# A change to a kernel

A Trainium2 kernel in raw Bass. Each change is traced through the code before it is run; then its result is given, and at the end why.

## The inputs

From the reference program:

~~~python
kernel_name = 'mk_vit_tower_cls_d1_tok_img1024_r4_720e75'
~~~

The reference program's inputs, by name, type and shape:

~~~text
x: float32 [32, 3, 96, 96]
cls_tok: float32 [1, 1, 256]
L0_tok_W: float32 [256, 768]
L0_tok_b: float32 [256]
L0_tok_pos_embd: float32 [1, 36, 256]
L0_attn_Wq: float32 [256, 256]
L0_attn_Wk: float32 [256, 256]
L0_attn_Wv: float32 [256, 256]
L0_attn_Wo: float32 [256, 256]
L0_attn_Wg1: float32 [256, 16]
L0_attn_Wg2: float32 [16, 256]
L0_attn_ln_w: float32 [256]
L0_attn_ln_b: float32 [256]
L0_ffn_gate_weight: float32 [32, 256]
L0_ffn_gate_bias: float32 [32]
L0_ffn_w_gate: float32 [32, 256, 128]
L0_ffn_w_up: float32 [32, 256, 128]
L0_ffn_w_down: float32 [32, 128, 256]
L0_ffn_shared_w_gate: float32 [256, 128]
L0_ffn_shared_w_up: float32 [256, 128]
L0_ffn_shared_w_down: float32 [128, 256]
L0_ffn_anchor_w_gate: float32 [16, 256, 64]
L0_ffn_anchor_w_up: float32 [16, 256, 64]
L0_ffn_anchor_w_down: float32 [16, 64, 256]
~~~

## The kernel

This version passes the check below. Parts that the changes do not touch are left out, as marked.

~~~python
from contextlib import ExitStack
import numpy as np
import concourse.bass as bass
from concourse import mybir
F32 = mybir.dt.float32
I32 = mybir.dt.int32
U32 = mybir.dt.uint32
ALU = mybir.AluOpType
ACT = mybir.ActivationFunctionType
AX = mybir.AxisListType
P = 128
D = 256
KC = D // P
IMAGES, PATCHES = 32, 36
SEQ = PATCHES + 1
TOKENS = IMAGES * SEQ
PC = 3 * 16 * 16 // P
HEADS, HD = 16, 16
TT = 3 * SEQ
TP = 112
TILES = [TT] * (IMAGES // 3) + [IMAGES % 3 * SEQ]
NT = len(TILES)
BLOCKS = [[0, 1, 2, 3], [4, 5, 6, 7], [8, 9, 10]]
BT = 4 * TT
EPS = 1e-5
EXPERTS, GROUPS, TOPK = 32, 4, 6
GE = EXPERTS // GROUPS
ANCHORS = 16
LISTS = EXPERTS + ANCHORS
CHOICES = TOPK + 1
ROUTED_SCALE, ANCHOR_ALPHA = 0.2, 0.1
HIDDEN, ANCHOR_HIDDEN = P, P // 2
UP_COLS, ANCHOR_UP_COLS = KC * 2 * HIDDEN, KC * 2 * ANCHOR_HIDDEN
WX, ANCHOR_WX = UP_COLS + D, ANCHOR_UP_COLS + D
W_COLS = EXPERTS * WX + ANCHORS * ANCHOR_WX
LIST_ROWS = TOKENS
DUMMY_ROW = LISTS * LIST_ROWS
ROW = D + LISTS + 1
ROUTED_TILES = (TOKENS * TOPK + EXPERTS * (P - 1)) // P
ANCHOR_TILES = (TOKENS + ANCHORS * (P - 1)) // P
XT = ROUTED_TILES + ANCHOR_TILES
CH = 4
FILL_ROW = NT * TP
SUM_ROWS = 11 * P
EARLY_COLS = 23276
PIECES = [(0, 4), (4, 7), (7, 9), (9, 10), (10, NT)]
assert FILL_ROW + P <= SUM_ROWS
TABLE_AFTER = 7
BIG = 3.0e38
assert CH == 4 and XT % CH == 0
def cols(t):
    return (t % 4) * TT
def build(nc, pt, wt, posr, brow, wqkv, wo, wg1, wg2, lnwb, gwt, gbias, sgu, sd, wx,
          ident_c, cmask_c, hmask_c, cs_c, before_c, small_c, out):
    with ExitStack() as ctx:
        def sb(name, shape, dt=F32):
            return ctx.enter_context(nc.sbuf_tensor(name, shape, dt))
        def sem(name):
            return ctx.enter_context(nc.semaphore(name))
        W = sb("W", [P, W_COLS])
        taken = [W_COLS - EARLY_COLS]
        late = [taken[0]]
        def early(shape):
            n = int(np.prod(shape))
            v = W[:, taken[0]:taken[0] + n]
            taken[0] += n
            assert taken[0] <= W_COLS
            if len(shape) == 2:
                return v.rearrange("p (a b) -> p a b", b=shape[1])
            if len(shape) == 3:
                return v.rearrange("p (a b c) -> p a b c", b=shape[1], c=shape[2])
            return v
# ... lines 73 to 105 left out
        before = sb("before", [P, P])
        ones = sb("ones", [P, P])
        small = sb("small", [P, 3 * LISTS + 16 + 2])
        iota_l, base0, tri4, pcol = (small[:, 0:LISTS], small[:, LISTS:2 * LISTS],
                                     small[:, 2 * LISTS:2 * LISTS + 16], small[:, 2 * LISTS + 16:2 * LISTS + 17])
        w_start = small[:, 2 * LISTS + 17:3 * LISTS + 17]
        h = sb("h", [P, NT, D])
        xrow = sb("xrow", [P, NT, ROW])
        xrow_i = xrow[:, :, :].bitcast(I32)
        x2T = sb("x2T", [P, KC, TOKENS])
# ... lines 116 to 133 left out
        rnk = sb("rnk", [P, LISTS])
        slot_f = sb("slot_f", [P, CHOICES])
        slot = sb("slot", [P, NT, CHOICES], I32)
        wsum = sb("wsum", [P, 2, 4])
        cnt_i = sb("cnt_i", [P, LISTS], I32)
        tabf = sb("tabf", [P, 6, LISTS])
        tcol = sb("tcol", [P, 8])
        table = sb("table", [1, 3, P], I32)
# ... lines 142 to 145 left out
        def later(n):
            v = e_sb[:, at[0]:at[0] + n]
            at[0] += n
            assert at[0] <= 2 * HEADS * TT
            return v
        G = later(4 * ROW).rearrange("p (u r) -> p u r", u=4)
        GT = later(2 * D).rearrange("p (u k s) -> p u k s", u=2, k=KC)
        S = later(2 * P).rearrange("p (u s) -> p u s", u=2)
        H = later(2 * P).rearrange("p (u s) -> p u s", u=2)
        HT = later(2 * P).rearrange("p (u s) -> p u s", u=2)
        UPW = sb("UPW", [P, 2, UP_COLS])
        Y = later(4 * D).rearrange("p (u s) -> p u s", u=4)
# ... lines 158 to 162 left out
        B = [ctx.enter_context(nc.psum_tensor(f"B{i}", [P, 512], F32)) for i in range(8)]
        rows_d = nc.dram_tensor("rows_d", [DUMMY_ROW + P, ROW], F32).ap()
        sums_d = [nc.dram_tensor(f"sums{c}_d", [SUM_ROWS, D], F32).ap() for c in range(CH)]
        ld = {n: sem(f"ld_{n}") for n in ("patch1", "patch2", "first", "consts", "rest", "lists", "late0", "late1", "late2")}
        chunk = [sem(f"chunk{c}") for c in range(PC)]
        h_emb, xn_ok, xnT_ok = sem("h_emb"), sem("xn_ok"), sem("xnT_ok")
        emb_ps, xnT_ps, qk_ps, v_ps = sem("emb_ps"), sem("xnT_ps"), sem("qk_ps"), sem("v_ps")
# ... lines 170 to 178 left out
        scat, scat_anchor, empty = sem("scat"), sem("scat_anchor"), sem("empty")
        cols_ok, table_ps, table_ok = sem("cols_ok"), sem("table_ps"), sem("table_ok")
        sgu_ps, ssilu_ok, sh_ok, shT_ps, shT_ok, sd_ps, hs_ok = (
            sem("sgu_ps"), sem("ssilu_ok"), sem("sh_ok"), sem("shT_ps"), sem("shT_ok"), sem("sd_ps"), sem("hs_ok"))
        g_ld = [sem(f"g_ld{u}") for u in range(4)]
        T_ps, gt_ok, U_ps, silu_ok, H_ok, upw_ok, D_ps, Y_ok = (
            sem("T_ps"), sem("gt_ok"), sem("U_ps"), sem("silu_ok"), sem("H_ok"), sem("upw_ok"), sem("D_ps"), sem("Y_ok"))
        added = [sem(f"added{c}") for c in range(CH)]
        meta_ok = sem("meta_ok")
        fin_ld = [(sem(f"fin_ld{q}a"), sem(f"fin_ld{q}b")) for q in range(len(PIECES))]
        fin_ok, fin_pair, out_st = sem("fin_ok"), sem("fin_pair"), sem("out_st")
        block = ctx.enter_context(nc.Block())
        def is_anchor(i, anchor):
            return i >= ROUTED_TILES if isinstance(i, int) else anchor
        def groups(eng, body):
            def straight(lo, hi):
                for i in range(lo, hi):
                    body(i, i, i >= ROUTED_TILES)
            def loop(lo, hi, anchor):
                with eng.Fori(lo // 4, hi // 4) as j:
                    for u in range(4):
                        body(4 * j + u, u + 4, anchor)
            last_routed = (ROUTED_TILES - 2) // 4 * 4
            first_anchor = -(-(ROUTED_TILES + 2) // 4) * 4
            straight(0, 4)
            loop(4, last_routed, False)
            straight(last_routed, first_anchor)
            loop(first_anchor, XT - 4, True)
            straight(XT - 4, XT)
        def entry(engine, q, i, top):
            return nc.values_load(table[0:1, q, bass.ds(i, 1)], engines=(engine,), min_val=0, max_val=top,
                                  skip_runtime_bounds_check_because="the table is computed within these bounds")
        def load_chunk(eng, c):
            eng.dma_start(w_patch[:, c, :], wt[:, c, :]).then_inc(chunk[c], 16)
            eng.dma_start(patches[:, 0, c, :], pt[:, c, 0:BT]).then_inc(chunk[c], 16)
        EMBED_BANK = [0, 1, 2, 3]
        EMBED_BANK_LATER = [7, 6, 7, 6]
        def up_bank(t):
            return B[(6 if t < 4 else 4) + t % 2]
        @block.sync
        def _(sp):
            def load_patches(b):
                n = sum(TILES[t] for t in BLOCKS[b])
                sp.dma_start(patches[:, b % 2, :, 0:n], pt[:, :, b * BT:b * BT + n]).then_inc(ld[f"patch{b}"], 16)
            for c in range(0, PC, 2):
                load_chunk(sp, c)
            for dst, src in ((posb, posr), (brow_sb, brow)):
                sp.dma_start(dst[:, :], src).then_inc(ld["first"], 16)
            for dst, src in ((ident, ident_c), (small, small_c)):
                sp.dma_start(dst[:, :], src).then_inc(ld["consts"], 16)
# ... lines 229 to 237 left out
            sp.dma_start(rows_d[0:DUMMY_ROW, :].rearrange("(l r) n -> r l n", r=LIST_ROWS)[0:P, :, :],
                         padrow[:, :].unsqueeze(1).to_broadcast([P, LISTS, ROW])).then_inc(empty, 16)
            sp.dma_start(W[:, 0:late[0]], wx[:, 0:late[0]]).then_inc(ld["lists"], 16)
            for c in range(CH):
                sp.dma_start(sums_d[c].rearrange("(a p) n -> p a n", p=P),
                             padrow[:, 0:D].unsqueeze(1).to_broadcast([P, SUM_ROWS // P, D])).then_inc(ini_d, 16)
            sp.dma_start(rows_d[DUMMY_ROW:DUMMY_ROW + P, :], padrow[:, :]).then_inc(ini_d, 16)
            sp.wait_ge(emb_ps, len(BLOCKS[0]))
            load_patches(2)
            def load_late(part):
                lo, hi = late[part], late[part + 1]
                sp.dma_start(W[:, lo:hi], wx[:, lo:hi]).then_inc(ld[f"late{part}"], 16)
# ... lines 250 to 252 left out
            load_late(1)
            sp.wait_ge(slot_ok, NT)
            load_late(2)
            sp.wait_ge(scat, 16 * NT * TOPK)
            sp.wait_ge(ini_d, 16 * (CH + 1))
            sp.wait_ge(table_ok, 1)
            def load_rows(i, u, anchor):
                if isinstance(i, int) and i == ROUTED_TILES:
                    sp.wait_ge(scat_anchor, 16 * NT)
                if not isinstance(i, int) or i >= 4:
                    sp.wait_ge(T_ps, i - 3)
                    sp.wait_ge(meta_ok, i - 3)
                else:
                    sp.wait_ge(en_ok, 4 * NT)
                row = entry(mybir.EngineType.SP, 1, i, DUMMY_ROW)
                sp.dma_start(G[:, u % 4, :], rows_d[bass.ds(row, P), :]).then_inc(g_ld[u % 4], 16)
            groups(sp, load_rows)
            sp.wait_ge(D_ps, XT)
            for q, (lo, hi) in enumerate(PIECES):
                for c in range(CH):
                    if q == 0:
                        sp.wait_ge(added[c], 16 * (XT // CH))
                    sp.dma_start(sums[:, c, lo:hi, :], sums_d[c][lo * TP:hi * TP, :]
                                 .rearrange("(t p) n -> p t n", p=TP)).then_inc(fin_ld[q][c // 2], 16)
            out_v = out.rearrange("(t p) n -> p t n", p=TP)
            for q, (lo, hi) in enumerate(PIECES):
                sp.wait_ge(fin_ok, q + 1)
                sp.dma_start(out_v[:, lo:hi, :], h[0:TP, lo:hi, :]).then_inc(out_st, 16)
            sp.wait_ge(out_st, 16 * len(PIECES))
        @block.gpsimd
        def _(pool):
            pool.memset(ones[:, :], 1.0).then_inc(ini, 1)
            pool.memset(padrow[:, 0:ROW - 1], 0.0)
            pool.iota(padrow_i[:, ROW - 1:ROW], pattern=[[0, 1]], base=FILL_ROW, channel_multiplier=1).then_inc(ini, 1)
            pool.memset(xrow[:, :, D + EXPERTS:D + LISTS], ANCHOR_ALPHA)
            pool.iota(xrow_i[:, :, ROW - 1], pattern=[[TP, NT]], base=0, channel_multiplier=1).then_inc(ini, 1)
            pool.memset(h[:, :, :], 0.0).then_inc(ini, 1)
            pool.wait_ge(ini, 4)
            pool.wait_ge(ld["rest"], 16 * 11)
            def split_heads(t):
                n = TILES[t]
                pool.wait_ge(qkT_ok, t + 1)
                if t >= 2:
                    pool.wait_ge(en_ps, 4 * (t - 1))
                for k in range(KC):
                    pool.tensor_tensor(q_heads[:, t % 2, 8 * k:8 * k + 8, 0:n],
                                       qT[:, t % 2, k, 0:n].unsqueeze(1).to_broadcast([P, 8, n]),
                                       hmask[:, :].unsqueeze(2).to_broadcast([P, 8, n]), ALU.mult).then_inc(qh_ok, 1)
            def scatter(t, choices, done):
                n = TILES[t]
                for j in choices:
                    pool.indirect_dma_start(rows_d, bass.IndirectOffsetOnAxis(ap=slot[0:n, t, j:j + 1], axis=0),
                                            xrow[0:n, t, :], None).then_inc(done, 16)
            for b, tiles in enumerate(BLOCKS):
                for t in tiles:
                    split_heads(t)
                if b == 1:
                    pool.wait_ge(empty, 16)
                if b:
                    for t in BLOCKS[b - 1]:
                        pool.wait_ge(slot_ok, t + 1)
                        scatter(t, range(TOPK), scat)
                        scatter(t, [TOPK], scat_anchor)
            for t in BLOCKS[-1]:
                pool.wait_ge(slot_ok, t + 1)
                scatter(t, range(TOPK), scat)
            for t in BLOCKS[-1]:
                scatter(t, [TOPK], scat_anchor)
            def add_rows(i, u, anchor):
                c = u % CH
                pool.wait_ge(Y_ok, i + 1)
                pool.nop(nofuse=True)
                pool.indirect_dma_start(sums_d[c], bass.IndirectOffsetOnAxis(ap=tok[:, c:c + 1], axis=0),
                                        Y[:, c, :], None, compute_op=ALU.add).then_inc(added[c], 16)
            groups(pool, add_rows)
            for q, (lo, hi) in enumerate(PIECES):
                pool.wait_ge(fin_ld[q][1], 16 * 2)
                pool.tensor_tensor(sums[:, 2, lo:hi, :], sums[:, 2, lo:hi, :], sums[:, 3, lo:hi, :],
                                   ALU.add).then_inc(fin_pair, 1)
        @block.tensor
        def _(pe):
            def out_project(t):
                n = TILES[t]
                pe.wait_ge(ynT_ok, t + 1)
                if t >= 2:
                    pe.wait_ge(h2_ok, t - 1)
                for k in range(KC):
                    m = pe.matmul(B[4 + t % 2][0:n, 0:D], ynT[:, t % 2, k, 0:n], w_o[:, k, :],
                                  start=k == 0, stop=k == KC - 1)
                m.then_inc(wo_ps, 1)
            def route(t):
                n, r = TILES[t], t * TT
                pe.wait_ge(x2T_ok, t + 1)
                if t >= 2:
                    pe.wait_ge(rt_ok, t - 1)
                for k in range(KC):
                    m = pe.matmul(B[t % 2][0:n, 0:EXPERTS], x2T[:, k, r:r + n], w_route[:, k, :],
                                  start=k == 0, stop=k == KC - 1)
                m.then_inc(rt_ps, 1)
            def rank(t):
                n, at = TILES[t], t % 4 * P
                pe.wait_ge(ch_ok, t + 1)
                pe.matmul(B[7][0:n, at:at + LISTS], before[0:n, 0:n], chosen[0:n, t % 4, :], start=True, stop=True)
                pe.matmul(B[7][:, at + LISTS:at + 2 * LISTS], ones[0:n, :], chosen[0:n, t % 4, :],
                          start=True, stop=True).then_inc(rank_ps, 1)
            def embed(t, bank):
                n, b = TILES[t], t // 4
                pe.wait_ge(ld[f"patch{b}"], 16)
                for c in range(PC):
                    m = pe.matmul(B[bank][0:n, 0:D], patches[:, b % 2, c, cols(t):cols(t) + n], w_patch[:, c, :],
                                  start=c == 0, stop=c == PC - 1)
                m.then_inc(emb_ps, 1)
            def transpose2(bank, src, n, done):
                for k in range(KC):
                    m = pe.transpose(bank[:, k * TT:k * TT + n], src[0:n, k * P:(k + 1) * P], ident[0:n, 0:n])
                m.then_inc(done, 1)
# ... lines 369 to 381 left out
            def gate(t):
                n = TILES[t]
                pe.wait_ge(g1_ok, t + 1)
                if t >= 2:
                    pe.wait_ge(gate_ok, t - 1)
                pe.matmul(B[t % 2][0:n, 0:D], g1T[:, t % 2, 0:n], w_g2[:, :], start=True, stop=True).then_inc(gate_ps, 1)
            def qk_transpose(t):
                n = TILES[t]
                pe.wait_ge(rope_ok, t + 1)
                if t >= 2:
                    pe.wait_ge(qkT_ok, t - 1)
                for k in range(2 * KC):
                    m = pe.transpose(B[2 + t % 2][:, k * TT:k * TT + n], qk[0:n, t % 4, k * P:(k + 1) * P],
                                     ident[0:n, 0:n])
                m.then_inc(qkT_ps, 1)
            def energies(t):
                n = TILES[t]
                for g in range(4):
                    i = 4 * t + g
                    if g % 2 == 0:
                        pe.wait_ge(qh_ok, 2 * t + g // 2 + 1)
                    if i >= 3:
                        pe.wait_ge(en_ok, i - 2)
                    pe.matmul(B[4 + i % 3][0:n, 0:4 * n], kT[:, t % 2, g // 2, 0:n],
                              q_heads[:, t % 2, 4 * g:4 * g + 4, 0:n],
                              start=True, stop=True).then_inc(en_ps, 1)
            def attend(t):
                n = TILES[t]
                pe.wait_ge(en_ok, 4 * t + 4)
                if t >= 2:
                    pe.wait_ge(og_ok, t - 1)
                for hd in range(HEADS):
                    m = pe.matmul(B[t % 2][0:n, hd * HD:(hd + 1) * HD], energy[0:n, t % 2, hd, 0:n],
                                  v_sb[0:n, t % 4, hd * HD:(hd + 1) * HD], start=True, stop=True)
                m.then_inc(av_ps, 1)
            def s_up(t):
                n, r = TILES[t], t * TT
                if t >= 2:
                    pe.wait_ge(sh_ok, t - 1)
                for k in range(KC):
                    m = pe.matmul(up_bank(t)[0:n, 0:D], x2T[:, k, r:r + n], w_sgu[:, k, :],
                                  start=k == 0, stop=k == KC - 1)
                m.then_inc(sgu_ps, 1)
            def s_transpose(t):
                n = TILES[t]
                pe.wait_ge(sh_ok, t + 1)
                if t >= 2:
                    pe.wait_ge(shT_ok, t - 1)
                pe.transpose(B[2 + t % 2][:, 0:n], H[0:n, t % 2, :], ident[0:n, 0:n]).then_inc(shT_ps, 1)
            def s_down(t):
                n = TILES[t]
                pe.wait_ge(shT_ok, t + 1)
                if t >= 2:
                    pe.wait_ge(hs_ok, t - 1)
                pe.matmul(B[t % 2][0:n, 0:D], HT[:, t % 2, 0:n], w_sd[:, :],
                          start=True, stop=True).then_inc(sd_ps, 1)
# ... lines 438 to 526 left out
            def table_rows():
                pe.wait_ge(cols_ok, 1)
                for q in range(3):
                    pe.matmul(B[6][0:1, q * P:(q + 1) * P], tcol[:, q:q + 1], ident[:, :], start=True, stop=True)
                pe.matmul(B[6][:, 3 * P:4 * P], ones[:, :], dups[:, :], start=True, stop=True).then_inc(table_ps, 1)
# ... lines 532 to 557 left out
            def turn_rows(i, u):
                pe.wait_ge(g_ld[u % 4], (i - u % 4) * 4 + 16)
                for k in range(KC):
                    m = pe.transpose(B[u % 2][:, k * P:(k + 1) * P], G[:, u % 4, k * P:(k + 1) * P], ident[:, :])
                m.then_inc(T_ps, 1)
            def up(i, u, anchor):
                pe.wait_ge(gt_ok, i + 1)
                pe.wait_ge(upw_ok, i + 1)
                parts = 1 if anchor else 2
                for m in range(parts):
                    for k in range(KC):
                        at = (k * parts + m) * P
                        mm = pe.matmul(B[2 + u % 2][:, m * P:(m + 1) * P], UPW[:, u % 2, at:at + P], GT[:, u % 2, k, :],
                                       start=k == 0, stop=k == KC - 1)
                mm.then_inc(U_ps, 1)
            def down(i, u, anchor):
                size, at = (ANCHOR_WX, ANCHOR_UP_COLS) if anchor else (WX, UP_COLS)
                e = entry(mybir.EngineType.PE, 0, i, W_COLS - size)
                pe.wait_ge(H_ok, i + 1)
                pe.matmul(B[6 + u % 2][:, 0:D], H[:, u % 2, :], W[:, bass.ds(e, size)][:, at:at + D],
                          start=True, stop=True).then_inc(D_ps, 1)
            def list_tile(i, u, anchor):
                up(i, u, anchor)
                if not isinstance(i, int) or i + 2 < XT:
                    turn_rows(i + 2, u + 2)
                if not isinstance(i, int) or i >= 1:
                    down(i - 1, u - 1, is_anchor(i - 1, anchor))
            turn_rows(0, 0)
            turn_rows(1, 1)
            groups(pe, list_tile)
            down(XT - 1, XT - 1, True)
        @block.scalar
        def _(act):
            for c in range(1, PC, 2):
                load_chunk(act, c)
            def gate_tanh(t):
                n = TILES[t]
                act.wait_ge(gate_ps, t + 1)
                act.activation(gate_th[0:n, t % 4, :], B[t % 2][0:n, 0:D], ACT.Tanh, scale=0.5).then_inc(gate_ok, 1)
            def copy2(dst, bank, n, s, v, done):
                act.wait_ge(s, v)
                act.copy(dst, bank[:, 0:KC * TT].rearrange("p (k t) -> p k t", k=KC)[:, :, 0:n]).then_inc(done, 1)
            def normal(dst, src, t, done):
                n = TILES[t]
                act.activation(dst, src, ACT.Identity, scale=nwt[0:n, 1, t % 4:t % 4 + 1],
                               bias=nwt[0:n, 3, t % 4:t % 4 + 1]).then_inc(done, 1)
            def s_silu(t):
                n = TILES[t]
                act.wait_ge(sgu_ps, t + 1)
                if t >= 2:
                    act.wait_ge(sh_ok, t - 1)
                act.activation(S[0:n, t % 2, :], up_bank(t)[0:n, 0:P], ACT.Silu).then_inc(ssilu_ok, 1)
            def s_copy(t):
                n = TILES[t]
                act.wait_ge(shT_ps, t + 1)
                if t >= 2:
                    act.wait_ge(sd_ps, t - 1)
                act.copy(HT[:, t % 2, 0:n], B[2 + t % 2][:, 0:n]).then_inc(shT_ok, 1)
            def qk_copy(t):
                n = TILES[t]
                act.wait_ge(qkT_ps, t + 1)
                if t >= 2:
                    act.wait_ge(en_ps, 4 * (t - 1))
                act.copy(qT[:, t % 2, :, 0:n], B[2 + t % 2][:, 0:KC * TT]
                         .rearrange("p (k t) -> p k t", k=KC)[:, :, 0:n])
                act.copy(kT[:, t % 2, :, 0:n], B[2 + t % 2][:, KC * TT:2 * KC * TT]
                         .rearrange("p (k t) -> p k t", k=KC)[:, :, 0:n]).then_inc(qkT_ok, 1)
            for b, tiles in enumerate(BLOCKS):
                t0, t1 = tiles[0], tiles[-1] + 1
                def x_copy(t):
                    copy2(xnT[:, :, cols(t):cols(t) + TILES[t]], B[2 + t % 2], TILES[t], xnT_ps, t + 1, xnT_ok)
# ... lines 629 to 653 left out
                def yn_copy(t):
                    n = TILES[t]
                    act.wait_ge(ynT_ps, t + 1)
                    if t >= 2:
                        act.wait_ge(wo_ps, t - 1)
                    for k in range(KC):
                        m = act.activation(ynT[:, t % 2, k, 0:n], B[2 + t % 2][:, k * TT:k * TT + n], ACT.Identity,
                                           scale=ln_wb[:, k, 0:1], bias=ln_wb[:, k, 1:2])
                    m.then_inc(ynT_ok, 1)
# ... lines 663 to 671 left out
                def x2_copy(t):
                    n, r = TILES[t], t * TT
                    copy2(x2T[:, :, r:r + n], B[2 + t % 2], n, x2T_ps, t + 1, x2T_ok)
# ... lines 675 to 699 left out
            s_copy(NT - 1)
            def list_weights(i, anchor):
                size = ANCHOR_WX if anchor else WX
                return W[:, bass.ds(entry(mybir.EngineType.Activation, 0, i, W_COLS - size), size)]
            def copy_up(weights, u, anchor):
                n = ANCHOR_UP_COLS if anchor else UP_COLS
                act.copy(UPW[:, u % 2, 0:n], weights[:, 0:n]).then_inc(upw_ok, 1)
            def hidden_silu(i, u, anchor):
                n = ANCHOR_HIDDEN if anchor else HIDDEN
                ahead = not isinstance(i, int) or i + 2 < XT
                if ahead:
                    weights = list_weights(i + 2, is_anchor(i + 2, anchor))
                act.wait_ge(U_ps, i + 1)
                act.activation(S[0:n, u % 2, :], B[2 + u % 2][0:n, 0:P], ACT.Silu).then_inc(silu_ok, 1)
                if ahead:
                    copy_up(weights, u + 2, is_anchor(i + 2, anchor))
                if not isinstance(i, int) or i >= 1:
                    weigh(i - 1, u - 1)
            def weigh(i, u):
                act.wait_ge(D_ps, i + 1)
                act.wait_ge(meta_ok, i + 1)
                if not isinstance(i, int) or i >= CH:
                    act.wait_ge(added[u % 4], (i - u % 4) * (16 // CH))
                act.copy(tok[:, u % 4:u % 4 + 1], tok_of[:, bass.ds(i, 1)])
                act.activation(Y[:, u % 4, :], B[6 + u % 2][:, 0:D], ACT.Copy, scale=wcol[:, bass.ds(i, 1)]).then_inc(Y_ok, 1)
            act.wait_ge(ld["lists"], 16)
            for part in range(3):
                act.wait_ge(ld[f"late{part}"], 16)
            act.wait_ge(table_ok, 1)
            copy_up(list_weights(0, False), 0, False)
            copy_up(list_weights(1, False), 1, False)
            groups(act, hidden_silu)
            weigh(XT - 1, XT - 1)
        @block.vector
        def _(dve):
            count, norms = [0], [0]
            def step(ins):
                count[0] += 1
                ins.then_inc(dchain, 1)
                dve.wait_ge(dchain, count[0])
            def stat(src, t, w=0):
                n = TILES[t]
                step(dve.bn_stats(stats[0:n, t % 4, :], src))
                step(dve.bn_aggr(mv[0:n, w, t % 4, :], stats[0:n, t % 4, :]))
            def deviations(k, eps, w=0):
                v, y, a = nwt[:, 0, 0:k], nwt[:, 1, 0:k], nwt[:, 2, 0:k]
                vi, yi = nwt_i[:, 0, 0:k], nwt_i[:, 1, 0:k]
                step(dve.tensor_scalar(v, mv[:, w, 0:k, 1], eps, None, ALU.add))
                step(dve.tensor_scalar(yi, vi, -0.5, float(0x5F3759DF), ALU.mult, ALU.add))
                for _ in range(3):
                    step(dve.scalar_tensor_tensor(a, y, -0.5, y, ALU.mult, ALU.mult))
                    step(dve.tensor_tensor(a, a, v, ALU.mult))
                    step(dve.scalar_tensor_tensor(y, a, 1.5, y, ALU.add, ALU.mult))
                norms[0] += 1
                dve.scalar_tensor_tensor(nwt[:, 3, 0:k], mv[:, w, 0:k, 0], -1.0, y, ALU.mult, ALU.mult).then_inc(ln_ok, 1)
                dve.wait_ge(ln_ok, norms[0])
            def choose(b):
# ... lines 757 to 794 left out
                for u in range(k):
                    dve.reduce_sum(chosen[0:n, u, :], oh[0:n, u].rearrange("p j e -> p e j"), axis=AX.X).then_inc(ch_ok, 1)
                dve.wait_ge(ch_ok, t1)
                w = xrow[0:n, t0:t1, D:D + EXPERTS]
# ... lines 799 to 803 left out
                dve.tensor_tensor(w, w, wsum[0:n, 1, 0:k].unsqueeze(2).to_broadcast([n, k, EXPERTS]),
                                  ALU.mult).then_inc(ch_done, 1)
                dve.wait_ge(ch_done, b + 1)
            def place(t, t1):
                n, at = TILES[t], t % 4 * P
                dve.wait_ge(rank_ps, t1)
                step(dve.tensor_tensor(rnk[0:n, :], B[7][0:n, at:at + LISTS], base[0:n, :], ALU.add))
                dve.tensor_tensor(base[:, :], base[:, :], B[7][:, at + LISTS:at + 2 * LISTS], ALU.add)
                step(dve.tensor_tensor(prod[0:n], oh[0:n, t % 4], rnk[0:n, :].unsqueeze(1).to_broadcast([n, CHOICES, LISTS]),
                                       ALU.mult))
                step(dve.reduce_sum(slot_f[0:n, :], prod[0:n], axis=AX.X))
                dve.tensor_copy(slot[0:n, t, :], slot_f[0:n, :]).then_inc(slot_ok, 1)
                dve.wait_ge(slot_ok, t + 1)
            def embedded(t, bank):
                n = TILES[t]
                dve.wait_ge(emb_ps, t + 1)
                dve.tensor_tensor(h[0:n, t, :], B[bank][0:n, 0:D], posb[0:n, :], ALU.add).then_inc(h_emb, 1)
                dve.wait_ge(h_emb, t + 1)
            def rope(t):
# ... lines 823 to 828 left out
                def tab(i, lo, hi):
                    return cossin[0:n, i, lo:hi].unsqueeze(1).to_broadcast([n, 2 * HEADS, hi - lo])
                dve.tensor_tensor(a, q, tab(0, 0, HD), ALU.mult)
                dve.tensor_tensor(r_[:, :, 0:half], q[:, :, half:HD], tab(1, 0, half), ALU.mult)
                step(dve.tensor_tensor(r_[:, :, half:HD], q[:, :, 0:half], tab(1, half, HD), ALU.mult))
                dve.tensor_tensor(q, a, r_, ALU.add).then_inc(rope_ok, 1)
                dve.wait_ge(rope_ok, t + 1)
            def mask_energy(t):
                n = TILES[t]
                if t >= 2:
                    dve.wait_ge(av_ps, t - 1)
                for g in range(4):
                    i = 4 * t + g
                    dve.wait_ge(en_ps, i + 1)
                    dve.tensor_tensor(energy[0:n, t % 2, 4 * g:4 * g + 4, 0:n],
                                      B[4 + i % 3][0:n, 0:4 * n].rearrange("p (h t) -> p h t", h=4),
                                      causal[0:n, 0:n].unsqueeze(1).to_broadcast([n, 4, n]),
                                      ALU.mult).then_inc(en_ok, 1)
            def apply_gate(t):
                n = TILES[t]
                dve.wait_ge(av_ps, t + 1)
                dve.wait_ge(gate_ok, t + 1)
                dve.scalar_tensor_tensor(xn[0:n, t % 4, :], gate_th[0:n, t % 4, :], 1.0,
                                         B[t % 2][0:n, 0:D], ALU.add, ALU.mult).then_inc(og_ok, 1)
                dve.wait_ge(og_ok, t + 1)
                stat(xn[0:n, t % 4, :], t)
            def s_mult(t):
                n = TILES[t]
                dve.wait_ge(ssilu_ok, t + 1)
                if t >= 2:
                    dve.wait_ge(shT_ps, t - 1)
                dve.tensor_tensor(H[0:n, t % 2, :], S[0:n, t % 2, :], up_bank(t)[0:n, P:2 * P],
                                  ALU.mult).then_inc(sh_ok, 1)
            def s_add(t):
                n = TILES[t]
                dve.wait_ge(sd_ps, t + 1)
                dve.tensor_tensor(h[0:n, t, :], B[t % 2][0:n, 0:D], h[0:n, t, :], ALU.add).then_inc(hs_ok, 1)
            step(dve.memset(mv[:, :, :, :], 1.0))
            dve.wait_ge(ld["first"], 16 * 2)
            dve.wait_ge(ini, 4)
            step(dve.tensor_tensor(posb[:, :], posb[:, :], brow_sb[:, :], ALU.add))
# ... lines 870 to 920 left out
            def shared(t):
                s_mult(t)
                s_add(t - 2)
# ... lines 924 to 931 left out
            step(dve.tensor_scalar(cnt_i[:, :], counts, float(P - 1), None, ALU.add))
            step(dve.tensor_scalar(cnt_i[:, :], cnt_i[:, :], 7, None, ALU.logical_shift_right))
            step(dve.tensor_copy(tiles_of, cnt_i[:, :]))
            dve.tensor_tensor_scan(ends[:, 0:EXPERTS], ones[:, 0:EXPERTS], tiles_of[:, 0:EXPERTS], 0.0, ALU.mult, ALU.add)
            step(dve.tensor_tensor_scan(ends[:, EXPERTS:LISTS], ones[:, 0:ANCHORS], tiles_of[:, EXPERTS:LISTS],
                                        float(ROUTED_TILES), ALU.mult, ALU.add))
            step(dve.tensor_tensor(starts, ends, tiles_of, ALU.subtract))
            shared(6)
            dve.tensor_scalar(mine, starts, pcol, None, ALU.is_le)
# ... lines 941 to 955 left out
            dve.tensor_scalar(dups[:, :], ident[:, :], dup_c, None, ALU.mult)
            dve.tensor_scalar(weight_c, weight_c, float(D), None, ALU.add).then_inc(cols_ok, 1)
            for t in range(8, NT):
                shared(t)
                if t == TABLE_AFTER + 1:
                    dve.wait_ge(table_ps, 1)
                    dve.tensor_copy(table[:, :, :].rearrange("p a b -> p (a b)"), B[6][0:1, 0:3 * P])
                    dve.tensor_scalar(fresh[:, :], B[6][:, 3 * P:4 * P], pcol, None, ALU.is_le).then_inc(table_ok, 1)
                    dve.wait_ge(table_ok, 1)
            s_add(NT - 2)
            s_add(NT - 1)
            def take_rows(i, v):
                dyn = not isinstance(i, int)
                dve.wait_ge(T_ps, i + 1)
                if dyn or i >= 2:
                    dve.wait_ge(U_ps, i - 1)
                dve.tensor_copy(GT[:, v % 2, :, :].rearrange("p k s -> p (k s)"), B[v % 2][:, 0:D]).then_inc(gt_ok, 1)
                at = entry(mybir.EngineType.DVE, 2, i, ROW - 1)
                dve.tensor_tensor(wcol[:, bass.ds(i, 1)], G[:, v % 4, bass.ds(at, 1)], fresh[:, bass.ds(i, 1)], ALU.mult)
                dve.tensor_copy(tok_of[:, bass.ds(i, 1)], G_i[:, v % 4, ROW - 1:ROW]).then_inc(meta_ok, 1)
            def hidden(i, u, anchor):
                dve.wait_ge(silu_ok, i + 1)
                if anchor:
                    if isinstance(i, int) and i < ROUTED_TILES + 2:
                        dve.memset(H[ANCHOR_HIDDEN:P, u % 2, :], 0.0)
                    n = ANCHOR_HIDDEN
                    ups = B[2 + u % 2][n:2 * n, 0:P]
                else:
                    n = HIDDEN
                    ups = B[2 + u % 2][:, P:2 * P]
                dve.tensor_tensor(H[0:n, u % 2, :], S[0:n, u % 2, :], ups, ALU.mult).then_inc(H_ok, 1)
                if not isinstance(i, int) or i + 2 < XT:
                    take_rows(i + 2, u + 2)
            take_rows(0, 0)
            take_rows(1, 1)
            groups(dve, hidden)
            def add_sums(q, c):
                lo, hi = PIECES[q]
                return dve.tensor_tensor(h[0:TP, lo:hi, :], h[0:TP, lo:hi, :], sums[:, c, lo:hi, :], ALU.add)
            for q in range(len(PIECES)):
# ... lines 996 to 1000 left out
def host_layout(a):
    f = {k: np.asarray(v) for k, v in a.items()}
    def chunks(m):
        return m.reshape(-1, P, m.shape[-1]).transpose(1, 0, 2)
# ... lines 1005 to 1010 left out
    wq, wk, wv = f["L0_attn_Wq"], f["L0_attn_Wk"], f["L0_attn_Wv"]
    def lists(gate, up, down):
        n, _, hidden = gate.shape
        both = np.stack([m.reshape(n, KC, P, hidden).transpose(2, 0, 1, 3) for m in (gate, up)], 3)
        w = np.zeros((P, n, 2 * KC * hidden + D), gate.dtype)
        w[:, :, 0:2 * KC * hidden] = both.reshape(P, n, 2 * KC * hidden)
        w[0:hidden, :, 2 * KC * hidden:] = down.transpose(1, 0, 2)
        return w.reshape(P, -1)
    wx = np.concatenate([lists(f["L0_ffn_w_gate"], f["L0_ffn_w_up"], f["L0_ffn_w_down"]),
                         lists(f["L0_ffn_anchor_w_gate"], f["L0_ffn_anchor_w_up"], f["L0_ffn_anchor_w_down"])], 1)
    return dict(
        pt=chunks(patches.reshape(PC * P, TOKENS)), wt=chunks(f["L0_tok_W"].T),
        posr=np.tile(pos, (3, 1)), brow=np.tile(bias, (3, 1)),
        wqkv=chunks(np.concatenate([wq, wk, wv], 1)), wo=chunks(f["L0_attn_Wo"]), wg1=chunks(f["L0_attn_Wg1"]),
        wg2=f["L0_attn_Wg2"], lnwb=chunks(np.stack([f["L0_attn_ln_w"], f["L0_attn_ln_b"]], 1)),
        gwt=chunks(f["L0_ffn_gate_weight"].T), gbias=np.tile(f["L0_ffn_gate_bias"], (P, 1)),
# ... lines 1027 to 1037 left out
    before = np.triu(np.ones((P, P), np.float32), 1)
# ... lines 1039 to 1047 left out
def kernel(**inputs):
# ... lines 1049 to 1052 left out
    for name, a in {**host_layout(inputs), **constants()}.items():
        a = np.ascontiguousarray(a)
        arrays[f"in_{name}"] = a
        args[name] = nc.dram_tensor(f"in_{name}", a.shape, mybir.dt.from_np(a.dtype), kind="ExternalInput").ap()
    out = nc.dram_tensor("out_h", (FILL_ROW, D), F32, kind="ExternalOutput").ap()
# ... lines 1058 to 1062 left out
~~~

## The check

Each version is built for the chip and then run in the instruction-level simulator with its race detector on. The run must end, and the outputs must be finite and agree with the reference within bounds. A version can fail by a data race, a semaphore race, a deadlock, NaN or inf, wrong values, a read of memory that it has not written, or a refusal by the build. The simulator fills memory that was never written with NaN and refuses most reads of bytes that still belong to an earlier tile. The race detector takes semaphore waits and drains, with what follows from them, as order. Queue order serves between TensorE's matmuls and transposes, except in the row-tile case below; on another engine it does not order a compute instruction's write after an earlier compute instruction's read, whatever the distance. It also counts as data races, when nothing orders them, two engines on one PSUM bank and 32-partition quadrant, reads included; two matmuls from different row tiles of one tiling mode into one bank and quadrant; and two Pool instructions in which different Q7 cores both read or both write the same 16 partitions, the cores being counted from each operand's start partition. A wait on an engine's compute instruction covers its earlier compute instructions. Most reads of SBUF or PSUM bytes last written under another tensor's name are refused, padding included.

## Change 1, to the kernel above

~~~diff
--- before.py
+++ after.py
@@ -35,7 +35,8 @@
 W_COLS = EXPERTS * WX + ANCHORS * ANCHOR_WX
 LIST_ROWS = TOKENS
 DUMMY_ROW = LISTS * LIST_ROWS
-ROW = D + LISTS + 1
+ROW = D + EXPERTS + 1
+ANCHOR_ROW = EXPERTS * LIST_ROWS
 ROUTED_TILES = (TOKENS * TOPK + EXPERTS * (P - 1)) // P
 ANCHOR_TILES = (TOKENS + ANCHORS * (P - 1)) // P
 XT = ROUTED_TILES + ANCHOR_TILES
@@ -48,6 +49,8 @@
 TABLE_AFTER = 7
 BIG = 3.0e38
 assert CH == 4 and XT % CH == 0
+PER_CHAIN = [len(range(ANCHOR_TILES + (c - ANCHOR_TILES) % CH, XT, CH)) for c in range(CH)]
+BEFORE_CHAIN = [(ANCHOR_TILES + (c - ANCHOR_TILES) % CH - c) // CH for c in range(CH)]
 def cols(t):
     return (t % 4) * TT
 def build(nc, pt, wt, posr, brow, wqkv, wo, wg1, wg2, lnwb, gwt, gbias, sgu, sd, wx,
@@ -134,6 +137,7 @@
         rnk = sb("rnk", [P, LISTS])
         slot_f = sb("slot_f", [P, CHOICES])
         slot = sb("slot", [P, NT, CHOICES], I32)
+        place_of = sb("place_of", [P, NT], I32)
         wsum = sb("wsum", [P, 2, 4])
         cnt_i = sb("cnt_i", [P, LISTS], I32)
         tabf = sb("tabf", [P, 6, LISTS])
@@ -163,6 +167,7 @@
         B = [ctx.enter_context(nc.psum_tensor(f"B{i}", [P, 512], F32)) for i in range(8)]
         rows_d = nc.dram_tensor("rows_d", [DUMMY_ROW + P, ROW], F32).ap()
         sums_d = [nc.dram_tensor(f"sums{c}_d", [SUM_ROWS, D], F32).ap() for c in range(CH)]
+        anchored_d = nc.dram_tensor("anchored_d", [DUMMY_ROW - ANCHOR_ROW + P, D], F32).ap()
         ld = {n: sem(f"ld_{n}") for n in ("patch1", "patch2", "first", "consts", "rest", "lists", "late0", "late1", "late2")}
         chunk = [sem(f"chunk{c}") for c in range(PC)]
         h_emb, xn_ok, xnT_ok = sem("h_emb"), sem("xn_ok"), sem("xnT_ok")
@@ -184,29 +189,38 @@
         T_ps, gt_ok, U_ps, silu_ok, H_ok, upw_ok, D_ps, Y_ok = (
             sem("T_ps"), sem("gt_ok"), sem("U_ps"), sem("silu_ok"), sem("H_ok"), sem("upw_ok"), sem("D_ps"), sem("Y_ok"))
         added = [sem(f"added{c}") for c in range(CH)]
+        stored = [sem(f"stored{c}") for c in range(CH)]
+        got_anchor = sem("got_anchor")
         meta_ok = sem("meta_ok")
         fin_ld = [(sem(f"fin_ld{q}a"), sem(f"fin_ld{q}b")) for q in range(len(PIECES))]
         fin_ok, fin_pair, out_st = sem("fin_ok"), sem("fin_pair"), sem("out_st")
         block = ctx.enter_context(nc.Block())
         def is_anchor(i, anchor):
-            return i >= ROUTED_TILES if isinstance(i, int) else anchor
+            return i < ANCHOR_TILES if isinstance(i, int) else anchor
         def groups(eng, body):
             def straight(lo, hi):
                 for i in range(lo, hi):
-                    body(i, i, i >= ROUTED_TILES)
+                    body(i, i, i < ANCHOR_TILES)
             def loop(lo, hi, anchor):
                 with eng.Fori(lo // 4, hi // 4) as j:
                     for u in range(4):
                         body(4 * j + u, u + 4, anchor)
-            last_routed = (ROUTED_TILES - 2) // 4 * 4
-            first_anchor = -(-(ROUTED_TILES + 2) // 4) * 4
-            straight(0, 4)
-            loop(4, last_routed, False)
-            straight(last_routed, first_anchor)
-            loop(first_anchor, XT - 4, True)
+            last_anchor = (ANCHOR_TILES - 2) // 4 * 4
+            first_routed = -(-(ANCHOR_TILES + 8) // 4) * 4
+            straight(0, 8)
+            loop(8, last_anchor, True)
+            straight(last_anchor, first_routed)
+            loop(first_routed, XT - 4, False)
             straight(XT - 4, XT)
-        def entry(engine, q, i, top):
-            return nc.values_load(table[0:1, q, bass.ds(i, 1)], engines=(engine,), min_val=0, max_val=top,
+        def routed_groups(eng, body):
+            first = -(-ANCHOR_TILES // 4) * 4
+            for i in range(ANCHOR_TILES, first):
+                body(i, i, False)
+            with eng.Fori(first // 4, XT // 4) as j:
+                for u in range(4):
+                    body(4 * j + u, u + 4, False)
+        def entry(engine, q, i, top, low=0):
+            return nc.values_load(table[0:1, q, bass.ds(i, 1)], engines=(engine,), min_val=low, max_val=top,
                                   skip_runtime_bounds_check_because="the table is computed within these bounds")
         def load_chunk(eng, c):
             eng.dma_start(w_patch[:, c, :], wt[:, c, :]).then_inc(chunk[c], 16)
@@ -253,25 +267,38 @@
             load_late(1)
             sp.wait_ge(slot_ok, NT)
             load_late(2)
-            sp.wait_ge(scat, 16 * NT * TOPK)
+            sp.wait_ge(scat_anchor, 16 * NT)
             sp.wait_ge(ini_d, 16 * (CH + 1))
             sp.wait_ge(table_ok, 1)
+            def store_anchored(i, u):
+                sp.wait_ge(Y_ok, i + 1)
+                row = entry(mybir.EngineType.SP, 1, i, DUMMY_ROW, ANCHOR_ROW)
+                sp.dma_start(anchored_d[bass.ds(row - ANCHOR_ROW, P), :], Y[:, u % 4, :]).then_inc(stored[u % 4], 16)
             def load_rows(i, u, anchor):
-                if isinstance(i, int) and i == ROUTED_TILES:
-                    sp.wait_ge(scat_anchor, 16 * NT)
+                if isinstance(i, int) and i == ANCHOR_TILES:
+                    sp.wait_ge(scat, 16 * NT * TOPK)
                 if not isinstance(i, int) or i >= 4:
                     sp.wait_ge(T_ps, i - 3)
-                    sp.wait_ge(meta_ok, i - 3)
+                    if not isinstance(i, int):
+                        if not anchor:
+                            sp.wait_ge(meta_ok, i - 3 - ANCHOR_TILES)
+                    elif i - 4 >= ANCHOR_TILES:
+                        sp.wait_ge(meta_ok, i - 3 - ANCHOR_TILES)
                 else:
                     sp.wait_ge(en_ok, 4 * NT)
                 row = entry(mybir.EngineType.SP, 1, i, DUMMY_ROW)
                 sp.dma_start(G[:, u % 4, :], rows_d[bass.ds(row, P), :]).then_inc(g_ld[u % 4], 16)
+                if not isinstance(i, int):
+                    if anchor:
+                        store_anchored(i - 7, u + 1)
+                elif 7 <= i < ANCHOR_TILES + 7:
+                    store_anchored(i - 7, i - 7)
             groups(sp, load_rows)
             sp.wait_ge(D_ps, XT)
             for q, (lo, hi) in enumerate(PIECES):
                 for c in range(CH):
                     if q == 0:
-                        sp.wait_ge(added[c], 16 * (XT // CH))
+                        sp.wait_ge(added[c], 16 * PER_CHAIN[c])
                     sp.dma_start(sums[:, c, lo:hi, :], sums_d[c][lo * TP:hi * TP, :]
                                  .rearrange("(t p) n -> p t n", p=TP)).then_inc(fin_ld[q][c // 2], 16)
             out_v = out.rearrange("(t p) n -> p t n", p=TP)
@@ -284,7 +311,6 @@
             pool.memset(ones[:, :], 1.0).then_inc(ini, 1)
             pool.memset(padrow[:, 0:ROW - 1], 0.0)
             pool.iota(padrow_i[:, ROW - 1:ROW], pattern=[[0, 1]], base=FILL_ROW, channel_multiplier=1).then_inc(ini, 1)
-            pool.memset(xrow[:, :, D + EXPERTS:D + LISTS], ANCHOR_ALPHA)
             pool.iota(xrow_i[:, :, ROW - 1], pattern=[[TP, NT]], base=0, channel_multiplier=1).then_inc(ini, 1)
             pool.memset(h[:, :, :], 0.0).then_inc(ini, 1)
             pool.wait_ge(ini, 4)
@@ -311,20 +337,32 @@
                 if b:
                     for t in BLOCKS[b - 1]:
                         pool.wait_ge(slot_ok, t + 1)
+                        scatter(t, [TOPK], scat_anchor)
                         scatter(t, range(TOPK), scat)
-                        scatter(t, [TOPK], scat_anchor)
             for t in BLOCKS[-1]:
                 pool.wait_ge(slot_ok, t + 1)
+                scatter(t, [TOPK], scat_anchor)
+            for t in BLOCKS[-1]:
                 scatter(t, range(TOPK), scat)
-            for t in BLOCKS[-1]:
-                scatter(t, [TOPK], scat_anchor)
+            def fetch_anchored(t):
+                n = TILES[t]
+                pool.indirect_dma_start(h[0:n, t, :], None, anchored_d,
+                                        bass.IndirectOffsetOnAxis(ap=place_of[0:n, t:t + 1], axis=0),
+                                        compute_op=ALU.add).then_inc(got_anchor, 16)
+            for c in range(CH):
+                pool.wait_ge(stored[c], 16 * len(range(c, ANCHOR_TILES, CH)))
+            pool.wait_ge(hs_ok, NT)
+            for t in range(NT):
+                fetch_anchored(t)
             def add_rows(i, u, anchor):
+                if is_anchor(i, anchor):
+                    return
                 c = u % CH
                 pool.wait_ge(Y_ok, i + 1)
                 pool.nop(nofuse=True)
                 pool.indirect_dma_start(sums_d[c], bass.IndirectOffsetOnAxis(ap=tok[:, c:c + 1], axis=0),
                                         Y[:, c, :], None, compute_op=ALU.add).then_inc(added[c], 16)
-            groups(pool, add_rows)
+            routed_groups(pool, add_rows)
             for q, (lo, hi) in enumerate(PIECES):
                 pool.wait_ge(fin_ld[q][1], 16 * 2)
                 pool.tensor_tensor(sums[:, 2, lo:hi, :], sums[:, 2, lo:hi, :], sums[:, 3, lo:hi, :],
@@ -585,7 +623,7 @@
             turn_rows(0, 0)
             turn_rows(1, 1)
             groups(pe, list_tile)
-            down(XT - 1, XT - 1, True)
+            down(XT - 1, XT - 1, False)
         @block.scalar
         def _(act):
             for c in range(1, PC, 2):
@@ -714,22 +752,29 @@
                 if ahead:
                     copy_up(weights, u + 2, is_anchor(i + 2, anchor))
                 if not isinstance(i, int) or i >= 1:
-                    weigh(i - 1, u - 1)
-            def weigh(i, u):
+                    weigh(i - 1, u - 1, is_anchor(i - 1, anchor))
+            def weigh(i, u, anchor):
                 act.wait_ge(D_ps, i + 1)
-                act.wait_ge(meta_ok, i + 1)
-                if not isinstance(i, int) or i >= CH:
-                    act.wait_ge(added[u % 4], (i - u % 4) * (16 // CH))
+                if anchor:
+                    if not isinstance(i, int) or i >= CH:
+                        act.wait_ge(stored[u % 4], (i - u % 4) * (16 // CH))
+                    act.activation(Y[:, u % 4, :], B[6 + u % 2][:, 0:D], ACT.Copy, scale=ANCHOR_ALPHA).then_inc(Y_ok, 1)
+                    return
+                act.wait_ge(meta_ok, i + 1 - ANCHOR_TILES)
+                if isinstance(i, int) and i < ANCHOR_TILES + CH:
+                    act.wait_ge(stored[u % 4], 16 * BEFORE_CHAIN[u % 4])
+                else:
+                    act.wait_ge(added[u % 4], (i - u % 4) * (16 // CH) - 16 * BEFORE_CHAIN[u % 4])
                 act.copy(tok[:, u % 4:u % 4 + 1], tok_of[:, bass.ds(i, 1)])
                 act.activation(Y[:, u % 4, :], B[6 + u % 2][:, 0:D], ACT.Copy, scale=wcol[:, bass.ds(i, 1)]).then_inc(Y_ok, 1)
             act.wait_ge(ld["lists"], 16)
             for part in range(3):
                 act.wait_ge(ld[f"late{part}"], 16)
             act.wait_ge(table_ok, 1)
-            copy_up(list_weights(0, False), 0, False)
-            copy_up(list_weights(1, False), 1, False)
+            copy_up(list_weights(0, True), 0, True)
+            copy_up(list_weights(1, True), 1, True)
             groups(act, hidden_silu)
-            weigh(XT - 1, XT - 1)
+            weigh(XT - 1, XT - 1, False)
         @block.vector
         def _(dve):
             count, norms = [0], [0]
@@ -812,6 +857,7 @@
                 step(dve.tensor_tensor(prod[0:n], oh[0:n, t % 4], rnk[0:n, :].unsqueeze(1).to_broadcast([n, CHOICES, LISTS]),
                                        ALU.mult))
                 step(dve.reduce_sum(slot_f[0:n, :], prod[0:n], axis=AX.X))
+                dve.tensor_scalar(place_of[0:n, t:t + 1], slot_f[0:n, TOPK:CHOICES], -float(ANCHOR_ROW), None, ALU.add)
                 dve.tensor_copy(slot[0:n, t, :], slot_f[0:n, :]).then_inc(slot_ok, 1)
                 dve.wait_ge(slot_ok, t + 1)
             def embedded(t, bank):
@@ -932,9 +978,10 @@
             step(dve.tensor_scalar(cnt_i[:, :], counts, float(P - 1), None, ALU.add))
             step(dve.tensor_scalar(cnt_i[:, :], cnt_i[:, :], 7, None, ALU.logical_shift_right))
             step(dve.tensor_copy(tiles_of, cnt_i[:, :]))
-            dve.tensor_tensor_scan(ends[:, 0:EXPERTS], ones[:, 0:EXPERTS], tiles_of[:, 0:EXPERTS], 0.0, ALU.mult, ALU.add)
+            dve.tensor_tensor_scan(ends[:, 0:EXPERTS], ones[:, 0:EXPERTS], tiles_of[:, 0:EXPERTS],
+                                   float(ANCHOR_TILES), ALU.mult, ALU.add)
             step(dve.tensor_tensor_scan(ends[:, EXPERTS:LISTS], ones[:, 0:ANCHORS], tiles_of[:, EXPERTS:LISTS],
-                                        float(ROUTED_TILES), ALU.mult, ALU.add))
+                                        0.0, ALU.mult, ALU.add))
             step(dve.tensor_tensor(starts, ends, tiles_of, ALU.subtract))
             shared(6)
             dve.tensor_scalar(mine, starts, pcol, None, ALU.is_le)
@@ -964,19 +1011,21 @@
                     dve.wait_ge(table_ok, 1)
             s_add(NT - 2)
             s_add(NT - 1)
-            def take_rows(i, v):
+            def take_rows(i, v, anchor):
                 dyn = not isinstance(i, int)
                 dve.wait_ge(T_ps, i + 1)
                 if dyn or i >= 2:
                     dve.wait_ge(U_ps, i - 1)
                 dve.tensor_copy(GT[:, v % 2, :, :].rearrange("p k s -> p (k s)"), B[v % 2][:, 0:D]).then_inc(gt_ok, 1)
+                if anchor:
+                    return
                 at = entry(mybir.EngineType.DVE, 2, i, ROW - 1)
                 dve.tensor_tensor(wcol[:, bass.ds(i, 1)], G[:, v % 4, bass.ds(at, 1)], fresh[:, bass.ds(i, 1)], ALU.mult)
                 dve.tensor_copy(tok_of[:, bass.ds(i, 1)], G_i[:, v % 4, ROW - 1:ROW]).then_inc(meta_ok, 1)
             def hidden(i, u, anchor):
                 dve.wait_ge(silu_ok, i + 1)
                 if anchor:
-                    if isinstance(i, int) and i < ROUTED_TILES + 2:
+                    if isinstance(i, int) and i < 2:
                         dve.memset(H[ANCHOR_HIDDEN:P, u % 2, :], 0.0)
                     n = ANCHOR_HIDDEN
                     ups = B[2 + u % 2][n:2 * n, 0:P]
@@ -985,10 +1034,11 @@
                     ups = B[2 + u % 2][:, P:2 * P]
                 dve.tensor_tensor(H[0:n, u % 2, :], S[0:n, u % 2, :], ups, ALU.mult).then_inc(H_ok, 1)
                 if not isinstance(i, int) or i + 2 < XT:
-                    take_rows(i + 2, u + 2)
-            take_rows(0, 0)
-            take_rows(1, 1)
+                    take_rows(i + 2, u + 2, is_anchor(i + 2, anchor))
+            take_rows(0, 0, True)
+            take_rows(1, 1, True)
             groups(dve, hidden)
+            dve.wait_ge(got_anchor, 16 * NT)
             def add_sums(q, c):
                 lo, hi = PIECES[q]
                 return dve.tensor_tensor(h[0:TP, lo:hi, :], h[0:TP, lo:hi, :], sums[:, c, lo:hi, :], ALU.add)
~~~

### Trace

1. Hunks in order.
- Constants: `ROW` becomes D+32+1 = 289. `ANCHOR_ROW`, `PER_CHAIN` and `BEFORE_CHAIN` are new.
- Buffers and semaphores: `place_of` [P,11] I32 in SBUF, DRAM `anchored_d`, `stored[0..3]`, `got_anchor`.
- `is_anchor`, `groups`, `routed_groups`, `entry`: anchors come first, and `entry` gains a lower bound.
- SP: the `scat` and `scat_anchor` waits trade places, `meta_ok` values are shifted, `store_anchored` is added, and final `added` waits use `PER_CHAIN`.
- Pool: the alpha memset goes, scatters are reordered, `fetch_anchored` gathers with add into `h`, and `add_rows` covers routed tiles only.
- PE: the last `down` is routed.
- ACT: `weigh` is split by kind, and the first copies are anchor-sized.
- DVE: `place_of` is written, the scans are re-based, `take_rows` returns early for anchors, the memset of `H` moves to i < 2, and a `got_anchor` wait is added.

2. Numbers. TOKENS = 1184. ROUTED_TILES = 11168//128 = 87, ANCHOR_TILES = 3216//128 = 25, XT = 112. `PER_CHAIN` = 21, 22, 22, 22, sum 87. `BEFORE_CHAIN` = 7, 6, 6, 6, sum 25. `groups` gives straight 0..7, anchor loop 8..19, straight 20..35, routed loop 36..107, straight 108..111. `routed_groups` gives 25..27, then 28..111. Every tile is visited once.

3. Does every anchor tile get stored? Static i = 7 stores tile 0. Loop i = 8..19 stores 1..12 with `u + 1`, and (i-7)%4 = (i+1)%4 agrees. Static i = 20..31 stores 13..24. All 25 are stored.

4. Can stores and loads wait on each other? `weigh(4)` needs `stored[0] >= 16`, from store 0, issued after load 7. Load 7 needs `T_ps >= 4`, reached in `list_tile(1)`, well before tile 4's down product. `weigh(28)` needs `stored[0] >= 112`, so store 24, after load 31. Load 31 needs `T_ps >= 28` and `meta_ok >= 3`; `take_rows(27)` runs in `hidden(25)`, also earlier. `weigh(29)` needs `added[1] >= 28*4 - 96 = 16`, the add of tile 25. Pool reaches it once all 25 stores land and `hs_ok >= 11`. No cycle is found. A late trip, `weigh(111)`: (111-3)*4 - 96 = 336 = 21 adds, right.

5. Buffer reuse. `G` of an anchor tile is read by PE only, so `T_ps >= i - 3` suffices; from i = 29 the `meta_ok` wait covers the DVE reads. ACT rewrites `Y[:, c]` after `stored[c]` or `added[c]`, each with one DMA in flight per chain, so 16-counts stay unambiguous. `got_anchor` is awaited only at its full 176.

6. `H` memset at tiles 0 and 1: can PE still be reading `H` from the shared expert? `s_add(NT - 1)` waits `sd_ps`, and the PE transposes precede that matmul in PE order. It closes. Partitions 64..127 stay zero until routed tiles write all 128.

7. `h` and the gather. `pool.wait_ge(hs_ok, NT)` covers all DVE additions; DVE waits `got_anchor` before `add_sums`. Accumulate from GpSimd is the kind of DMA the Trainium skill, in "DMA: Bandwidth & Descriptors", assigns to SWDGE. `place_of` is written before the `slot_ok` increment that Pool awaited. Its value is slot - 37888, within 0..18943.

8. Table. The anchor scan now starts from 0.0 and the routed one from 25.0, so unused tiles are the tail of 0..24 and the tail of 25..111. The owner selection after `mine` is left out and is not guessed at. What is printed: `entry` for q = 1 has top `DUMMY_ROW`, `rows_d` has P extra rows there filled from `padrow`, and `anchored_d` likewise has P rows beyond 16*1184 = 18944. These point to the unused tile's row being `DUMMY_ROW`, giving anchored rows 18944..19071, in bounds.

9. How many unused anchor tiles exist? Each of 1184 tokens takes one anchor list. An even spread of 74 per list needs 16 tiles and leaves 9 unused, 16..24. Needing 24 or 25 tiles would require almost every list to sit just past a multiple of 128, so at least two adjacent unused tiles are to be expected.

10. Are two stores to the same dummy rows ordered? Take tiles 23 and 24. SP runs:
`sp.wait_ge(Y_ok, i + 1)` and `sp.dma_start(anchored_d[...], Y[:, u % 4, :]).then_inc(stored[u % 4], 16)`.
Store 23 increments `stored[3]`; store 24 increments `stored[0]`. Before store 24, SP waits `Y_ok >= 25`. That follows `weigh(24)`, which waited `stored[0] >= 24*4 = 96`: stores 0, 4, ..., 20. Nothing in that path waits for store 23's increment. The loads between them, 30 and 31, wait `T_ps` and `meta_ok`, also independent of `stored[3]`. Thus both may be in flight and both write rows 18944..19071. The Trainium skill, in "DMA: Bandwidth & Descriptors", states that two DMAs through one queue are not ordered and that only the completion semaphore orders them. Equal values in both do not supply an order.

11. Does a second overlap exist? `dups` and `fresh` (`is_le` against `pcol`) suggest that a list's last tile backs up over rows already handled, with repeated rows weighted zero. If so, any anchor list over 128 tokens makes two adjacent stores overlap too; the anchor path has no `fresh` factor. The deciding lines are left out. The values would be identical, so this adds a race rather than wrong sums.

12. Why was this harmless before? Overlapping tiles and dummy tiles were only read from `rows_d`; additions went to `sums_d[c]`, one table per chain, each serialized by `added[c]`. The new `anchored_d` is one table written by four chains.

13. Remaining places. With `ROW` = 289, routed weight columns reach D+31 = 287 and the token index sits at 288. Anchor loads begin after `scat_anchor >= 176` while routed scatters write other lists' rows; `scat` is awaited at tile 25. SBUF growth is 44 bytes per partition, against a shrinking `xrow`.

14. Weighing. Counts, deadlock freedom and SBUF reuse close. The open fault is the unordered write-after-write in `anchored_d` between neighbouring unused anchor tiles, present on every schedule if those tiles carry the dummy row as the bounds suggest. The hidden table lines leave some doubt. The forecast is a data race in DRAM.

Verdict before the run: it fails with a data race (chance of passing: 33 in 100).

### Result

The version failed with a data race.

~~~text
RaceCondition: Single-core race (core 0)
WRITE(anchored_d) without proper synchronization with prior op WRITE(anchored_d) that updates stored0 to 16, but this WRITE only waited on stored0 >= 0. Both are SDMA packets (numbered per (queue, engine) ring, over the whole run, in the order their producers registered them): prior is packets on HWDGE queue of SP (qSPDynamicHW) engines 0,1,2,3,4,5,6,7,8,9,10,11,12,13,14,15 (#43 on engine 0); current is packets on HWDGE queue of SP (qSPDynamicHW) engines 0,1,2,3,4,5,6,7,8,9,10,11,12,13,14,15 (#45 on engine 0): the two DMAs spray these bytes over their engines differently (or the simulator does [cut]
Prior Instruction I-177 :  SP DMACopy out=[dt.float32@anchored_d_set:R[SP_tmp_175][[256, 128], [1, 256]], R64[SP_bcreg1_lo:SP_bcreg1_hi]] in=[dt.float32@e_sb_set+2436:[[3552, 128], [1, 256]], R64[SP_bcreg1_lo:SP_bcreg1_hi]] queue=qSPDynamicHW mode=Copy oob_is_err=True cce_op=AluOpType.bypass single_packet=False ant_dge_precooked=True  update:S[stored0]+=16
Current Instruction I-220 :  SP DMACopy out=[dt.float32@anchored_d_set:R[SP_tmp_218][[256, 128], [1, 256]], R64[SP_bcreg1_lo:SP_bcreg1_hi]] in=[dt.float32@e_sb_set+2692:[[3552, 128], [1, 256]], R64[SP_bcreg1_lo:SP_bcreg1_hi]] queue=qSPDynamicHW mode=Copy oob_is_err=True cce_op=AluOpType.bypass single_packet=False ant_dge_precooked=True  update:S[stored1]+=16
~~~

## Trying a fix

Step 11 found this, with the missing wait shown by step 10. I-177 is store 0 (`stored0`, `Y` at +2436); I-220 is store 1 (`stored1`, +2692, 256 elements on). The race pair, tiles 0 and 1, points to a likely backed-up last tile; the message is cut.

~~~diff
--- before.py
+++ after.py
@@ -273,4 +273,7 @@
             def store_anchored(i, u):
                 sp.wait_ge(Y_ok, i + 1)
+                if not isinstance(i, int) or i >= 1:
+                    prev = (u - 1) % 4
+                    sp.wait_ge(stored[prev], (i - 1 - prev) * 4 + 16)
                 row = entry(mybir.EngineType.SP, 1, i, DUMMY_ROW, ANCHOR_ROW)
                 sp.dma_start(anchored_d[bass.ds(row - ANCHOR_ROW, P), :], Y[:, u % 4, :]).then_inc(stored[u % 4], 16)
~~~

Each store now waits for the full count of the store before it: store 1 needs `stored[0]` at 16, store 24 needs `stored[3]` at 96. The chain orders every pair, backed-up and dummy tiles alike. The awaited store is already issued, so no cycle arises, and SP issues the next increment of that semaphore after the wait. The remaining risk is a fault later in the run, in the gather into `h` or the left-out table lines. Chance of passing: 82 in 100.

The patched version passed the check.

The pass confirms that ordering neighbouring stores closes the race; it was simulated, not run on a chip. The patch cures the race: each store waits for its predecessor's completion, which orders all earlier ones too. It gives up any overlap between stores, disjoint ones included, and SP holds back later loads meanwhile. That a last tile backs up rests on left-out lines and stays likely. No other printed line needs the same wait.

## Why change 1 failed

The deciding rule is in the Trainium skill, "DMA: Bandwidth & Descriptors": one queue does not order a write after an earlier write, and nothing orders writes on different engines, so the later store has to be ordered after the earlier one's full completion count. The earlier kernel was safe because its results went to four `sums_d[c]` tables, each serialized by `added[c]`.

On a chip (not run), each row of `anchored_d` mirrors one row of `rows_d`, so an overlap within a list writes equal bytes twice, and Pool waits for every store before it gathers. Likely only the checker objects.

The trace in hindsight. The forecast was right. Step 10 decided it with the missing wait between neighbouring stores in different chains. It followed the unused tiles 23 and 24, while the run shows tiles 0 and 1; step 11 had the likely real overlap, but only as a condition.

False: step 10, "The loads between them, 30 and 31". `load_rows(30)` issues its load before store 23, so only load 31 lies between.

Step 14, "The open fault is the unordered write-after-write in `anchored_d` between neighbouring unused anchor tiles", misses the reported pair, 0 and 1.

Step 11's "any anchor list over 128 tokens" is too wide: if the last tile backs up only to end at the list's last row, a count that is a multiple of 128 leaves no overlap.

Steps 8, 10, 11 and 14 rested on left-out table lines for the rows. The failing run settles that tiles 0 and 1 overlap. Whether unused tiles also collide was not shown; the patched version orders their stores as well.

To carry over. When results that went to per-chain tables are stored in one shared DRAM table at table-driven rows, check whether the row ranges of any two stores can overlap, and whether the later store is ordered, directly or through other waits, after the earlier one's full completion count.
